# A change to a kernel

A Trainium2 kernel in Tile. Each change is traced through the code before it is run; then its result is given, and at the end why.

## The inputs

From the reference program:

~~~python
kernel_name = 'mk_gnn_preln_d1_gnn_r8_06bf6d'
_drawn_inputs = setup_inputs
def setup_inputs(seed: int=0):
    np.random.seed(seed)
    _w = jnp.asarray
    def _rec_inputs():
        import jax
        import jax.numpy as jnp
        _gk = jax.random.key(seed)
        x = -0.0003713 + 1 * jax.random.normal(jax.random.fold_in(_gk, 1), (12500, 256), jnp.float32)
        _s = jax.random.randint(jax.random.fold_in(_gk, 2), (100000,), 0, 12500, jnp.int32)
        _d = jax.random.randint(jax.random.fold_in(_gk, 3), (100000,), 0, 12500, jnp.int32)
        _loop = jnp.arange(12500, dtype=jnp.int32)
        src = jnp.concatenate([_s, _d, _loop])
        dst = jnp.concatenate([_d, _s, _loop])
        _o = jnp.argsort(dst, stable=True)
        src = src[_o]
        dst = dst[_o]
        edge_type_8 = jax.random.randint(jax.random.fold_in(_gk, 12), (212500,), 0, 8, jnp.int32)
        return (x, src, dst, edge_type_8)
    x, src, dst, edge_type_8 = _rec_inputs()
    def _L0_gnn_setup():
        import jax, jax.numpy as jnp
        import numpy as np
        N_NODES = 6250
        N_EDGES = 100000
        IN_FEAT = 256
        OUT_FEAT = 256
        NUM_RELS = 8
        ALPHA = 0.5
        key = jax.random.key(seed)
        k1, k2, k3, k4, k5, k6 = jax.random.split(key, 6)
        x = jax.random.normal(k1, (N_NODES, IN_FEAT), dtype=jnp.float32)
        edge_index = jax.random.randint(k2, (2, N_EDGES), 0, N_NODES, dtype=jnp.int64)
        edge_type = jax.random.randint(k3, (N_EDGES,), 0, NUM_RELS, dtype=jnp.int64)
        gain = float(np.sqrt(2.0))
        lim_w = gain * float(np.sqrt(6.0 / (IN_FEAT + OUT_FEAT)))
        weight = jax.random.uniform(k4, (NUM_RELS, IN_FEAT, OUT_FEAT), dtype=jnp.float32, minval=-lim_w, maxval=lim_w)
        loop_weight = jax.random.uniform(k5, (IN_FEAT, OUT_FEAT), dtype=jnp.float32, minval=-lim_w, maxval=lim_w)
        h_bias = jnp.zeros((OUT_FEAT,), dtype=jnp.float32)
        return {'edge_index': edge_index, 'x': x, 'edge_type': edge_type, 'weight': weight, 'h_bias': h_bias, 'loop_weight': loop_weight}
    _L0_gnn_all = _L0_gnn_setup()
    _L0_gnn_in = {k: v for k, v in _L0_gnn_all.items() if k in ('weight', 'h_bias', 'loop_weight')}
    del _L0_gnn_all
    return {'x': x, 'src': src, 'dst': dst, 'edge_type_8': edge_type_8, 'L0_gnn_weight': _L0_gnn_in['weight'], 'L0_gnn_h_bias': _L0_gnn_in['h_bias'], 'L0_gnn_loop_weight': _L0_gnn_in['loop_weight']}
def setup_inputs(seed=0):
    import zlib
    import numpy as np
    out = dict(_drawn_inputs(seed))
    spreads = {'L0_gnn_h_bias': (0.0, 0.31)}
    factors = {}
    for name, (base, spread) in spreads.items():
        noise = np.random.default_rng([zlib.crc32(name.encode()), seed]).standard_normal(out[name].shape)
        drawn = base * np.exp(spread * noise) if base else spread * noise
        out[name] = jnp.asarray(drawn.astype(out[name].dtype))
    for name, factor in factors.items():
        out[name] = (out[name] * factor).astype(out[name].dtype)
    return out
~~~

## The kernel

This version passes the check below. Parts that the changes do not touch are left out, as marked.

~~~python
import dataclasses
from contextlib import ExitStack
import concourse.bass as bass
import concourse.tile as tile
from concourse import mybir
from concourse.masks import make_identity, make_lower_triangular
from concourse._compat import with_exitstack
F32 = mybir.dt.float32
BF16 = mybir.dt.bfloat16
U8 = mybir.dt.uint8
I32 = mybir.dt.int32
AF = mybir.ActivationFunctionType
ALU = mybir.AluOpType
AX = mybir.AxisListType
PSUM = bass.MemoryType.PSUM
DRAM = bass.MemoryType.DRAM
SYNC_DEP = mybir.DependencyInfo(mybir.DependencyClass.Sync, mybir.DependencyReason.DATA)
DVE = mybir.EngineType.DVE
SP = mybir.EngineType.SP
ACT = mybir.EngineType.Activation
P = 128
EPS = 1e-5
# ... lines 23 to 29 stand in the diff
SHIFT = 7
LASTS = 22
PLACES = 32
TURNS = 256
NEAR = 8
WIN = 22
TAPER = 1
REACH = ((0, 13), (5, 17))
GROUP = 128
SLOTS = 6
CLEARED = 3
RING = GROUP * SLOTS
# ... lines 42 to 49 left out
CLOSE = 8
# ... lines 51 to 62 left out
PAIR = 2
# ... lines 64 to 69 left out
BATCH = 4
# ... lines 71 to 80 left out
ROOM = 5
SHARE = 1.15
OVERDUE = 24
REGS = 16
class Plan:
    def __init__(self, N, E):
        U = PAIR * P
        first = RAW * U
        self.parts = []
        if E > first:
            size = int((P * U - SPARE) * E / (E - N))
# ... lines 92 to 98 stand in the diff
        self.NT = NU * PAIR - (1 if self.EU <= P else 0)
        a = size / P if E > first else EDGES
        self.rate = N / E * a
# ... lines 102 to 108 stand in the diff
        self.starts = [0, *range(rest, N, GROUP)] if rest else list(range(0, N, GROUP))
        self.ends = self.starts[1:] + [N]
        self.NG = len(self.starts)
        self.last = [
            min([NU - 1, *(int((e + 2 - b) / a) + (g < self.NG - SOON) for a, b in self.low)])
            for g, e in enumerate(self.ends)]
        self.last[-1] = NU - 1
        self.first = [
            max(0, min(int((s - WIN - 2 - b) / a) for a, b in self.high) - 1) if s else 0
            for s in self.starts]
        self.blocks = [
            [k for k in range(1, NB)
# ... lines 121 to 128 stand in the diff
    E = src.shape[0]
    KC = D // P
    R = w.shape[2] // D
    with tc.tile_pool(name="gd", bufs=1, space=DRAM) as gd, \
            tc.tile_pool(name="gc", bufs=1) as gc, \
            tc.tile_pool(name="gs", bufs=1) as gs, \
            tc.tile_pool(name="gp", bufs=1, space=PSUM) as gp:
        hx = gd.tile([N * R, D], F32, name="hx")
        acc = gd.tile([N + P, D], F32, name="gacc")
        before = gc.tile([P, P], F32, name="before")
        make_lower_triangular(nc, before, val=1.0, diag=False)
        spare = gc.tile([P, 1], F32, name="spare")
        nc.gpsimd.iota(spare, pattern=[[0, 1]], base=N, channel_multiplier=1,
# ... lines 142 to 145 left out
        def at(a, start, n):
            return a[start : start + n] if isinstance(start, int) else a[bass.ds(start, n)]
        def nodes(d0, n):
            hr = gs.tile([P, D], F32, name="g_hr")
            nc.sync.dma_start(hr[:n], at(h32, d0, n))
            xr = gs.tile([P, D], F32, name="g_xr")
            nc.sync.dma_start(xr[:n], at(x, d0, n))
# ... lines 153 to 162 left out
            nc.sync.dma_start(at(acc, d0, n), xr[:n])
# ... lines 164 to 171 left out
            nc.sync.dma_start(
                at(hx.rearrange("(n r) d -> n r d", r=R), d0, n), hs[:n])
        def edges(e0, n):
            column = [[1, n], [1, 1]]
            c = {}
            for name, a in (("s", src), ("d", dst), ("t", etype)):
                i = gs.tile([P, 1], I32, name=f"g_{name}")
                nc.sync.dma_start(i[:n], at(a, e0, n).rearrange("(p q) -> p q", q=1))
# ... lines 180 to 182 left out
            nc.sync.dma_start(row[:n, :n], at(dst, e0, n).unsqueeze(0).to_broadcast([n, n]))
# ... lines 184 to 191 left out
            nc.vector.tensor_sub(away[:n], spare[:n], c["d"][:n])
# ... lines 193 to 209 left out
        for body, total in ((nodes, N), (edges, E)):
# ... lines 211 to 215 left out
        nc.sync.dma_start(out, acc[:N])
# ... lines 217 to 228 left out
):
    nc = tc.nc
    N, D = x.shape
    E = src.shape[0]
    R = weight.shape[0]
# ... lines 234 to 236 left out
    assert all(o + n <= WIN for o, n in REACH)
    assert KC * R * WIN <= 512
    plan = Plan(N, E)
    NT = plan.NT
    U = PAIR * P
    NU = plan.NU
    EU = plan.EU
    NB = plan.NB
    TB, SB = (R - 1).bit_length(), SHIFT
    assert R == 1 << TB and N << (TB + SB) < 1 << 24
    assert RAW <= P and RAW % REGS == 0 and WIDE - U < 1 << SB and BEFORE + EDGES < WIDE and PAIR * BEFORE <= WIDE - U
# ... lines 248 to 250 left out
    h32 = dram.tile([N, D], F32, name="h32")
    h32_bytes = h32.bitcast(U8).rearrange("n d -> (n d)").unsqueeze(0)
    const = ctx.enter_context(tc.tile_pool(name="const", bufs=1))
# ... lines 254 to 258 left out
    low = const.tile([P, NB], F32, name="low")
    high = const.tile([P, NB], F32, name="high")
    counts = const.tile([P, NB], F32, name="counts")
    line = const.tile([P, XG * GROUP], F32, name="line")
# ... lines 263 to 268 left out
    own = const.tile([P, 2], F32, name="own")
# ... lines 270 to 272 left out
    NK = -(-(N + plan.skew) // RING)
    wraps = const.tile([P, NK], F32, name="wraps")
    def row_of(u):
        return (0, u) if u < RAW else (1 + (u - RAW) // P, (u - RAW) % P)
    NARROWED = max(0, (row_of(NU - 1)[1] + 1 - TAPER) // PAIR * PAIR)
# ... lines 278 to 285 left out
    with ExitStack() as main:
# ... lines 287 to 292 left out
        small = main.enter_context(tc.tile_pool(name="small", bufs=4))
# ... lines 294 to 296 left out
        marks = main.enter_context(tc.tile_pool(name="marks", bufs=1))
        selves = main.enter_context(tc.tile_pool(name="selves", bufs=SLOTS + 1))
        types = main.enter_context(tc.tile_pool(name="types", bufs=2))
        ps_e = main.enter_context(tc.tile_pool(name="ps_e", bufs=1, space=PSUM))
        banks = [ps_e.tile([P, 512], F32, name=f"ps{i}") for i in range(BANKS)]
        ps_c = main.enter_context(tc.tile_pool(name="ps_c", bufs=1, space=PSUM))
        fixed = ps_c.tile([P, 512], F32, name="fixed")
        iota_f = fixed[:, :C]
        packed = fixed[:, C : C + WIDE].bitcast(I32)
        assert C + WIDE <= 512
        ps_d = main.enter_context(tc.tile_pool(name="ps_d", bufs=1, space=PSUM))
        pt = ps_d.tile([P, 512], F32, name="pt")
        ps_o = main.enter_context(tc.tile_pool(name="ps_o", bufs=1, space=PSUM))
        outs = [ps_o.tile([P, 2, D], F32, name=f"po{i}") for i in range(2)]
        msg, oh, offsets, kind = {}, {}, {}, {}
        firsts, stops, loops, marked, typed, gidx, col = {}, {}, {}, {}, {}, {}, {}
        added, zeroed, listed, finished = {}, {}, set(), set()
        single, fetches, stores = {}, {SP: [], ACT: []}, []
        counters = [tc.alloc_semaphore(f"rows{i}") for i in range(COUNTERS)]
        fetched, summed = {}, {}
        landings = [tc.alloc_semaphore(f"landed{i}") for i in range(LANDINGS)]
        landed = {}
        state = {"h32": None}
        runs = {}
        def in_run(kind, i, last):
            name, count = runs.get(kind, (None, 0))
            key = f"{kind}{count}"
            if last:
                if name is not None:
                    tc.declare_fence(i.ins, group=key)
                runs[kind] = (None, count + 1)
# ... lines 328 to 335 left out
        def fill_in(b):
            nat = filled_in[b] = natural()
            nat["spans"] = small.tile([P, 2], I32, name="spans")
            if b == NB - 1:
                rows_ = plan.parts[b - 1][2]
                for name in "std":
                    nc.vector.memset(nat[name][(rows_ - 1) // 64 * 64 :], N if name == "d" else 0)
                nc.vector.memset(nat["spans"][:, 1:2], N)
        def load_indices(b):
# ... lines 345 to 347 left out
            if b == 0:
                for name, a in (("s", src), ("d", dst), ("t", etype)):
                    nc.sync.dma_start(nat[name][:, :U], bass.AP(
                        tensor=a.tensor, offset=a.offset, ap=[[U, P], [1, U]]))
                return nat
            start, stop, rows_ = plan.parts[b - 1]
            half = rows_ // 2
            tail = b == NB - 1
            back = stop - (rows_ - half) * EDGES - BEFORE
            for name, a, more in (("s", src, 0), ("d", dst, 1), ("t", etype, 0)):
                for r, n, begin in ((0, half, start - BEFORE), (half, rows_ - half - tail, back)):
                    nc.sync.dma_start(nat[name][r : r + n, : WIDE + more], bass.AP(
                        tensor=a.tensor, offset=a.offset + begin, ap=[[EDGES, n], [1, WIDE + more]]))
                if tail:
                    begin = stop - EDGES - BEFORE
                    nc.sync.dma_start(
                        nat[name][rows_ - 1 : rows_, : E - begin],
                        a[begin:E].rearrange("(p q) -> p q", p=1))
# ... lines 366 to 370 left out
        def turned(got, cols, to):
# ... lines 372 to 376 left out
            return [lambda: shared(
                turn, [(2, lambda: nc.vector.tensor_copy(to(), pt[:, :U]))], wait=SETTLE)]
        def work_tile(got, name, tag, dtype=F32):
            got[name] = ep.tile(
                [P, U if tag == 3 else WIDE], dtype, tag=f"work{tag}", name=name)
            return got[name]
        def core(got, name):
            return got[name][:, BEFORE : BEFORE + EDGES]
# ... lines 385 to 390 left out
        def compacted(got, bit, bits, n):
            def step(k):
# ... lines 393 to 397 left out
            return [lambda k=k: step(k) for k in range(bits)]
        def sources(b, got):
            if b == 0:
                def copy():
                    nc.vector.tensor_copy(work_tile(got, "sf", 2)[:, :U], got["s"][:, :U])
                return [copy, *turned(
                    got, "sf", lambda: gidx.setdefault(b, idx.tile([P, U], I32, name="gidx")))]
# ... lines 405 to 407 left out
            def layout():
                start, stop, n = plan.parts[b - 1]
# ... lines 410 to 413 left out
                nc.vector.tensor_scalar(
                    steps[:, v], rank, float(EDGES - U), float(-BEFORE), op0=ALU.mult, op1=ALU.add)
                nc.vector.scalar_tensor_tensor(
                    steps[:, v], later[:, v], float((U - EDGES) * n), steps[:, v],
                    op0=ALU.mult, op1=ALU.add)
                nc.vector.tensor_scalar(
                    own[:, v], rank, float(half - 1), float(stop - start - n * EDGES),
                    op0=ALU.is_equal, op1=ALU.mult)
                nc.vector.tensor_scalar(own[:, v], own[:, v], float(EDGES), None, op0=ALU.add)
                if n < P:
                    beyond = small.tile([P, 1], F32, name="beyond")
                    nc.vector.tensor_scalar(
                        beyond, rank, float(n), float(-EDGES - 1), op0=ALU.is_ge, op1=ALU.mult)
                    nc.vector.tensor_tensor(own[:, v], own[:, v], beyond, op=ALU.add)
            def spans():
                start, stop, n = plan.parts[b - 1]
# ... lines 430 to 438 left out
                nc.vector.tensor_scalar(
                    got["again"], apart, float(n * U - (stop - start)), middle[:, v],
# ... lines 441 to 457 left out
            def unpacks():
                nc.vector.tensor_single_scalar(
                    work_tile(got, "from", 5, I32)[:, :U], packed[:, :U], TB + SB,
                    op=ALU.logical_shift_right)
                nc.vector.tensor_scalar(
                    work_tile(got, "sf", 2)[:, :U], got["from"][:, :U], 0.0, float(N - 1),
                    op0=ALU.max, op1=ALU.min)
                nc.vector.tensor_single_scalar(
                    work_tile(got, "rest", 3, I32)[:, :U], packed[:, :U], (1 << (TB + SB)) - 1,
# ... lines 467 to 469 left out
            return [rises, *([layout] if fresh else []), spans, stays, shifts, codes, packs, *compacted(got, TB, SB, WIDE), unpacks,
                    *turned(got, "sf", lambda: gidx.setdefault(b, idx.tile([P, U], I32, name="gidx"))),
                    *kept_sources(b, got)]
        def last_edges(b, got):
# ... lines 474 to 477 left out
                    work_tile(got, "same", 5)[:, :EDGES], core(got, "s"), core(got, "d"),
                    op=ALU.is_equal)
            def ends():
# ... lines 481 to 483 left out
            def ours():
                got["ends"] = small.tile([P, 1], F32, name="number")
# ... lines 486 to 501 left out
                stops[b] = small.tile([P, 1], F32, name="ends")
                nc.vector.tensor_tensor(stops[b], firsts[b], got["ends"], op=ALU.add)
# ... lines 504 to 512 left out
            def begins():
                at = work_tile(got, "at", 0, I32)[:, :LASTS]
# ... lines 515 to 524 left out
        def columns(b, got):
# ... lines 526 to 528 left out
            def bases():
                if b == 0:
                    got["first"] = got["d"][:, 0:1]
                else:
# ... lines 533 to 535 left out
                    got["first"] = small.tile([P, 1], F32, name="first")
                    nc.vector.tensor_tensor(got["first"], up, got["from_"], op=ALU.add)
                got["base"] = small.tile([P, 1], F32, name="base")
                nc.vector.tensor_scalar(
                    got["base"], got["first"], low[:, b : b + 1], high[:, b : b + 1],
                    op0=ALU.max, op1=ALU.min)
            def plain():
                nc.vector.tensor_scalar(
                    work_tile(got, "col", 2)[:, :U], got["d"][:, :U], got["base"], None,
# ... lines 545 to 555 left out
            def plain_typed():
                nc.vector.scalar_tensor_tensor(
                    got["col"][:, :U], got["col"][:, :U], float(R), got["t"][:, :U],
# ... lines 559 to 564 left out
            def plain_sum():
                nc.vector.memset(counts[:, b : b + 1], 0.0)
                nc.vector.tensor_reduce(
                    counts[:RAW, b : b + 1], got["there"][:RAW, :U], AX.X, ALU.add)
            def offs():
                off = small.tile([P, 1], F32, name="off")
                nc.vector.tensor_tensor(off, got["from_"], got["base"], op=ALU.subtract)
                got["add"] = small.tile([P, PAIR], F32, name="add")
                for i, (_, o, _) in enumerate(halves):
# ... lines 574 to 577 left out
            def fits():
                fit = got["fit"] = small.tile([P, 1], F32, name="fit")
                nc.vector.scalar_tensor_tensor(
                    core(got, "stay"), line[:, :EDGES], got["own"], core(got, "stay"),
                    op0=ALU.is_lt, op1=ALU.mult, accum_out=fit)
                nc.vector.tensor_scalar(
                    fit, fit, got["ends"], got["own"], op0=ALU.add, op1=ALU.is_equal)
                far = small.tile([P, 4], F32, name="far")
                checks = [(got["again"], 0, U)]
                nc.vector.tensor_tensor(far[:, 0:1], got["first"], got["base"], op=ALU.subtract)
# ... lines 588 to 591 left out
                checks += [(far[:, i : i + 1], least, greatest) for i, least, greatest in (
                    (0, 0, WIN), (1, -NEAR, WIN), (2, 0, WIDE - U), (3, 0, WIDE - U))]
# ... lines 594 to 598 left out
            def there():
                nc.vector.tensor_scalar(
                    work_tile(got, "there", 1)[:, :U], line[:, :U], got["again"], None, op0=ALU.is_ge)
            def moved():
                work_tile(got, "col", 2)
                for i, (h, _, _) in enumerate(halves):
                    nc.vector.tensor_scalar(
                        got["col"][:, h], got["rest"][:, h], got["add"][:, i : i + 1], 0.0,
                        op0=ALU.add, op1=ALU.max)
            def to():
                for i, (h, _, n) in enumerate(halves):
# ... lines 610 to 614 left out
            def final():
                nc.vector.tensor_tensor(
                    got["col"][:, :U], got["col"][:, :U], got["there"][:, :U], op=ALU.mult)
            def valid():
                got["valid"] = small.tile([P, 1], F32, name="valid")
                nc.vector.scalar_tensor_tensor(
                    got["there"][:, :U], got["col"][:, :U], 0.0, got["there"][:, :U],
                    op0=ALU.is_gt, op1=ALU.mult, accum_out=got["valid"])
            def all_():
                nc.vector.scalar_tensor_tensor(
                    got["valid"], got["ends"], float(LASTS), got["valid"], op0=ALU.min, op1=ALU.add)
                nc.vector.tensor_tensor(
                    counts[:, b : b + 1], got["valid"], got["fit"], op=ALU.mult)
            if b == 0:
                return [
                    *kept_sources(b, got), bases, plain, plain_from, plain_to, plain_typed, plain_final, plain_sum, *turned(
                        got, "col", lambda: col.setdefault(b, cols.tile([P, U], F32, name="cols")))]
            return [bases, offs, fits, there, moved, to, final, valid, all_,
                    *turned(got, "col", lambda: col.setdefault(b, cols.tile([P, U], F32, name="cols")))]
# ... lines 634 to 653 left out
        def verdict(got):
# ... lines 655 to 659 left out
            def differs():
                nc.vector.tensor_scalar(flag, pt[0:1, 0:1], float(E), None, op0=ALU.not_equal)
# ... lines 662 to 666 left out
        done = {"norm": 0, "weights": False, "late": [], "tile": None, "free": 0, "step": False}
        def shared(first, then, ready=lambda: True, wait=0):
            if done["tile"] is None:
                first()
# ... lines 671 to 673 left out
            jobs.append((first, list(then), ready, done["tile"] + wait, done["step"]))
        def advance(t):
            if active:
                at, f, _ = active[0]
                if t is None and writes:
                    writes.pop(0)[2]()
                elif (t is None or at <= t) and not writes:
                    active.pop(0)
                    f()
                    if not active:
                        done["free"] = done["tile"] + ROOM
                return
            for k, (first, then, ready, at, of_step) in enumerate(jobs):
                if ready() and (t is None or max(at, done["free"]) <= t):
                    jobs.pop(k)
                    first()
                    active.extend((done["tile"] + d, f, of_step) for d, f in then)
                    return
        def step():
            while held():
                advance(None)
            done["step"] = True
            background.pop(0)[1]()
            done["step"] = False
        def held():
            return any(j[-1] for j in active) or any(j[-1] for j in jobs)
        def prepare(b):
# ... lines 701 to 706 stand in the diff
            k = min(XG, (N - d) // P)
            pieces += [(d, k, P)] if k else []
            if (N - d) // P < XG and (N - d) % P:
                pieces.append((d + k * P, 1, N - d - k * P))
        def rows_of(a, i):
            d, k, n = pieces[i]
            return a[d : d + k * n].rearrange("(k p) d -> p k d", p=n)
        bunch = []
        def moments(rows_, n, then, begun=None):
            if not bunch:
                bunch.append(small.tile([P, 2 * BATCH, 6], F32, name="stats") if begun is None else begun)
# ... lines 718 to 721 left out
            for row in rows_:
# ... lines 723 to 725 left out
                bunch.append(([row], n, None))
            bunch.append(([], n, then))
        def moments_by_scalar(stats, rows_, first):
            n = len(rows_)
            slots = stats[:, first : first + n, :]
            nc.vector.memset(slots, 0.0)
            for k, row in enumerate(rows_):
                nc.scalar.activation(
                    unused, row, AF.Identity, scale=1.0 / D, accum_out=slots[:, k, 1:2])
            for k, row in enumerate(rows_):
# ... lines 736 to 739 left out
        def close():
            if not bunch:
                return []
            stats, parts = bunch[0], bunch[1:]
            bunch.clear()
            rows_ = [(row, n) for r, n, _ in parts for row in r]
# ... lines 746 to 758 left out
            def after():
# ... lines 760 to 762 left out
                for j, (row, n) in enumerate(rows_):
                    nc.scalar.activation(
                        row, row, AF.Relu, bias=shift[:n, j : j + 1], scale=rstd[:n, j : j + 1])
                for _, _, then in parts:
# ... lines 767 to 770 left out
        def load_rows(i):
            if i < len(pieces):
                _, k, n = pieces[i]
                j = i % STAGED - ROWS
                if j < 0:
                    xts[i] = rowp.tile([P, XG, D], F32, tag="rows", name="xt")
                else:
                    xts[i] = w.rearrange("p c (a k d) -> p (c a) k d", k=XG, d=D)[:, j, :, :]
                nc.sync.dma_start(xts[i][:n, :k, :], rows_of(x, i))
        def norm_rows(i):
            d, k, n = pieces[i]
            xt = xts.pop(i)
            def rest():
# ... lines 784 to 786 left out
            moments([xt[:n, j, :] for j in range(k)], n, rest)
# ... lines 788 to 793 left out
        def filled(t):
            _, half, _ = place_of(t)
            return min(P, EU - half * P) if t // PAIR == NU - 1 and NB > 1 else P
        def single_rows(t):
            return ((t == NT - 1 or in_turn(t) and t + 2 * NEAR < NT)
                    and state["h32"] is not None and t // QUAD * QUAD >= state["h32"] + LATE + AHEAD)
        def begin_fetch(t):
# ... lines 801 to 803 left out
            for r, n, name in SOURCES:
                engine = SP if name == "SP" else ACT
                fetches[engine].append((
                    done["tile"] + HOLD,
                    lambda r=r, n=n, engine=engine: load_sources(t, r, n, engine)))
        def gather(t):
# ... lines 810 to 817 left out
            if single_rows(t) and t not in fetched and t - done["tile"] >= FAR:
# ... lines 819 to 821 left out
            at = i * P + u
            n = filled(t)
            of = direct[:, i : i + 1] if t < PAIR else gidx[b][:, at : at + 1]
# ... lines 825 to 835 left out
        def goal(t):
            lead = max(NEXT, AHEAD - max(0, t - NARROW) // SLOPE)
            lead = min(lead, max(CLOSE, (NT - t) // ENDING))
            return min(t + lead + 1, STARTED + STEEP * (t // PAIR * PAIR))
        def load_sources(t, r0, count, engine):
            b, _, u = place_of(t)
            _, vals = nc.values_load_multi_w_load_instructions(
                single[b][u : u + 1, r0 : r0 + count], engines=[engine],
                min_val=0, max_val=(N - 1) * D * 4,
# ... lines 845 to 847 left out
            def fetch_row(i, v):
# ... lines 849 to 853 left out
                if i == 0 and k >= COUNTERS:
                    tc.add_manual_dep(
                        j.ins, summed[k - COUNTERS], SYNC_DEP, reason="counter is at rest")
            for i, v in reversed(list(enumerate(vals))):
                fetches[engine].insert(0, (0, lambda i=i, v=v: fetch_row(i, v)))
        def fetch(n):
            for list_ in fetches.values():
                for _ in range(n):
                    if list_ and list_[0][0] <= done["tile"]:
# ... lines 863 to 880 left out
        def load_offsets(u0):
            n = min(REGS, NU - u0)
            b, q = row_of(u0)
            _, vals = nc.values_load_multi_w_load_instructions(
                place[b][0:1, q : q + n], engines=[DVE], min_val=0, max_val=RING - 1,
                skip_runtime_bounds_check_because="clamped to the ring where it is computed")
            for i, v in enumerate(vals):
                offsets[u0 + i] = v
        def edge_sums(at):
            final = NT % PAIR == 0 and at >= NT - PAIR and NT - 1 in fetched
            t = 2 * NT - PAIR - 1 - at if final else at
            m, o = msg.pop(t), oh.pop(t)
            if at % PAIR == 0:
# ... lines 894 to 896 left out
            i = at % PAIR
            b, half, _ = place_of(t)
            first, width = (R * n for n in reach_of(t))
            end = at == NT - 1 or i == PAIR - 1
            free = added.get(t // PAIR - BANKS)
# ... lines 902 to 910 left out
            for c in range(KC):
                j = nc.tensor.matmul(
                    ps[:, c, first : first + width], m[:used, c * P : (c + 1) * P], o[:used, :width],
# ... lines 914 to 920 left out
                else:
                    in_run("sums", j, (end or final) and (c == KC - 1 or at == NT - 1))
# ... lines 923 to 931 left out
        def add_sums(u, ps):
            empty = []
            for g in range(1, plan.NG):
                if plan.first[g] == u:
                    while plan.first[g] and (g, "slot") not in zeroed:
                        advance(None)
                    empty += [zeroed.pop(k) for k in [k for k in zeroed if k[0] == g]]
            at = offsets.pop(u)
            ps = ps.rearrange("p c (d r) -> p c r d", r=R)
            for c in [slice(0, KC)] if u < NU - 1 else [slice(c, c + 1) for c in range(KC)]:
                a = acc[:, c, :, bass.ds(at, WIN)]
# ... lines 943 to 945 left out
                added[u] = added[u, c.start] = i.ins
                for j in empty:
                    tc.add_manual_dep(i.ins, j.name, SYNC_DEP, reason="columns are empty")
        def slot(g):
            return (plan.starts[g] + plan.skew) % RING, plan.ends[g] - plan.starts[g]
        def clear(g):
# ... lines 952 to 954 left out
            zeroed[g, "slot"] = i.ins
        def turn_nodes(g, pool):
            n = plan.ends[g] - plan.starts[g]
            pst = pt[:, : KC * P].rearrange("p (c d) -> p c d", c=KC)
            def turn():
                rows_ = got["h", g // XG][:, g % XG, :]
# ... lines 961 to 967 left out
        def begin(g):
            s0, n = slot(g)
            q = g // XG
            o = plan.starts[g] - plan.starts[XG * q]
            turn, keep, pst = turn_nodes(g, selves)
            def own(r):
                of = typed[q][:, o : o + n].unsqueeze(1).to_broadcast([P, KC, n])
                i = nc.vector.scalar_tensor_tensor(
                    acc[:, :, r, s0 : s0 + n], of, float(r + 1), pst[:, :, :n],
                    op0=ALU.is_equal, op1=ALU.mult)
                in_run("own", i, r == R - 1)
                if r == R - 1:
                    zeroed[g, "slot"] = i.ins
            def write():
# ... lines 982 to 988 stand in the diff
            for k, b in enumerate(plan.blocks[q]):
                m = marks.tile([P, 2, XG * GROUP], BF16, tag=f"mark{k}", name="mark")
                for i, edge in enumerate((firsts[b], stops[b])):
                    in_run("marks", nc.vector.tensor_scalar(
                        m[:, i, :], line, edge, float(-plan.starts[XG * q]),
                        op0=ALU.subtract, op1=ALU.is_ge), b == plan.blocks[q][-1] and i == 1)
                marked[q].append((b, m))
        def find_types(q):
            def find():
                parts = [(b, m, i) for b, m in marked.pop(q) for i in range(2)]
                for b, m, i in parts:
                    in_run("types", nc.tensor.matmul(
                        pt[: PLACES + LASTS], loops[b][:, i, :], m[:, i, :],
                        start=(b, m, i) == parts[0], stop=(b, m, i) == parts[-1]),
                        (b, m, i) == parts[-1])
            def kinds_of():
                of = marks.tile([P, 2, XG * GROUP], BF16, tag="mark0", name="of")
                nc.vector.tensor_tensor(
                    of[:LASTS, 0, :].rearrange("p (h n) -> p h n", n=TURNS),
                    pt[PLACES : PLACES + LASTS, :].rearrange("p (h n) -> p h n", n=TURNS),
                    line[PLACES : PLACES + LASTS, :TURNS].unsqueeze(1).to_broadcast(
                        [LASTS, XG * GROUP // TURNS, TURNS]), op=ALU.is_equal)
                nc.vector.tensor_tensor(
                    of[:LASTS, 1, :], of[:LASTS, 0, :], pt[:LASTS, :], op=ALU.mult)
                marked[q] = of[:LASTS, 1, :]
            shared(find, [(2, kinds_of)])
            def spread():
                nc.tensor.matmul(pt, ones_b[:LASTS], marked.pop(q), start=True, stop=True)
            def types_of():
                typed[q] = types.tile([P, XG * GROUP], BF16, name="types")
                nc.vector.tensor_copy(typed[q], pt)
            shared(spread, [(1, types_of)], lambda: q in marked, wait=SETTLE)
        got = {}
        def shorts(q):
            return int(plan.ends[XG * q] - plan.starts[XG * q] < P)
        def load_groups(name, table, q):
            if XG * q >= plan.NG:
                return
            groups = list(range(XG * q, min(plan.NG, XG * (q + 1))))
            rows_ = got[name, q] = rowp.tile([P, XG, D], F32, tag="rows", name=f"{name}r")
            short = shorts(q)
            for g in groups[:short]:
                n = plan.ends[g] - plan.starts[g]
                nc.sync.dma_start(rows_[:n, g % XG, :], table[plan.starts[g] : plan.ends[g]])
            if groups[short:]:
                nc.sync.dma_start(
                    rows_[:, short : len(groups), :],
                    table[plan.starts[groups[short]] : plan.ends[groups[-1]]].rearrange(
                        "(k p) d -> p k d", p=P))
        def group_ahead(g):
            q, k = divmod(g, XG)
            def load(q):
                load_groups("x", x, q)
                if q < plan.typed:
                    load_groups("h", h32, q)
# ... lines 1044 to 1050 stand in the diff
                work.append((0.4, turned_nodes))
            if k == XG - 2:
                work.append((0.0, lambda: load(q + 1)))
            return work
        def wrap(g):
            i = nc.vector.tensor_add(
                acc[:, :, :, 0:WIN], acc[:, :, :, 0:WIN], acc[:, :, :, RING : RING + WIN])
            tc.add_manual_dep(i.ins, added[plan.last[g - 1]].name, SYNC_DEP, reason="sums complete")
            nc.vector.memset(acc[:, :, :, RING : RING + WIN], 0.0)
        def behind(i):
            tc.add_manual_dep(i.ins, latest["unit"], SYNC_DEP, reason="behind the last edges")
        def group_work(g):
            d0 = plan.starts[g]
            s0, n = slot(g)
            first_dep = set()
            final = plan.NG - 1 if plan.NG > SLOTS + 1 else None
            def biased(g):
                q, k = divmod(g, XG)
                n = plan.ends[g] - plan.starts[g]
                rows_ = got["x", q]
                nc.vector.tensor_add(rows_[:n, k, :], rows_[:n, k, :], outs[g % 2][:n, 1, :])
            def product(r, c, g=g):
                n = plan.ends[g] - plan.starts[g]
                if (r, c) == (R, 0):
                    while g == final and final - 2 not in finished:
                        late.pop(0)[1]()
                    got["out", g] = outs[g % 2][:, 0, :]
                if r == R:
                    while ("self", g) not in got:
                        advance(None)
# ... lines 1081 to 1087 left out
                if (r, c) == (R, 0) and g < 2:
                    tc.add_manual_dep(i.ins, done["bias"], SYNC_DEP, reason="one engine at a time")
                if r < R and c not in first_dep:
                    first_dep.update(range(KC) if g != final else [c])
                    of = added[plan.last[g]] if g != final else added[plan.last[g], c]
                    tc.add_manual_dep(i.ins, of.name, SYNC_DEP, reason="sums complete")
            def finish():
                finished.add(g)
                q, k = divmod(g, XG)
# ... lines 1097 to 1100 left out
                if final is not None and g != final and done["tile"] >= NT - HELD:
                    alone = rows_[:n, k, :]
                    stores.append((NT, lambda: nc.sync.dma_start(out[d0 : d0 + n], alone)))
                elif XG * (q + 2) >= plan.NG:
                    alone = rows_[:n, k, :]
                    stores.append((done["tile"] + STORE, lambda: nc.sync.dma_start(out[d0 : d0 + n], alone)))
                elif n < P:
                    nc.sync.dma_start(out[d0 : d0 + n], rows_[:n, k, :])
                elif k == XG - 1:
                    first = plan.starts[XG * q + shorts(q)]
                    to, of = out[first : d0 + n].rearrange("(k p) d -> p k d", p=P), rows_[:, shorts(q) :, :]
                    stores.append((done["tile"] + STORE, lambda: nc.sync.dma_start(to, of)))
                b = g + SLOTS
                q, k = divmod(b, XG)
                if b == XG * plan.typed:
# ... lines 1116 to 1124 stand in the diff
                        load_groups("h", h32, q + 1)
                    if k == XG - 2 and q >= plan.typed:
                        mark(q + 1)
                    if k == XG - 1 and q >= plan.typed:
                        find_types(q + 1)
            def last():
                done["late"].append((done["tile"] + REST, finish))
            def sooner(g):
                return final is not None and g > final - LOOPS
            if sooner(g + PAIR) and g + PAIR <= final:
                ended = finish
                def finish():
                    ended()
                    now = done["tile"]
                    for c in range(KC):
                        queue.append((now, now, 0.55, lambda c=c: product(R, c, g + PAIR)))
            work = []
            for r in ([] if sooner(g) else [R]) + list(range(R)):
                for c in range(KC):
                    work.append((0.55, lambda r=r, c=c: product(r, c)))
            if g == final:
                work = [(0.55, lambda r=r, c=c: product(r, c)) for c in range(KC) for r in range(R)]
            work.append((0.0, last))
            if final is not None and g == final - 1:
                work.append((0.0, lambda: biased(final)))
            return work
        with tc.manual_schedule():
            load = prepare(0)
            direct = const.tile([P, PAIR], I32, name="direct")
            with nc.allow_non_contiguous_dma(reason="one unit's indices, a column a tile"):
                nc.scalar.dma_start(direct, src[:U].rearrange("(i p) -> p i", p=P))
# ... lines 1156 to 1159 left out
            iota_i = marks.tile([P, XG * GROUP], I32, tag="mark0", name="iota_i")
            nc.gpsimd.iota(iota_i, pattern=[[1, XG * GROUP]], base=0, channel_multiplier=0)
            tid = small.tile([P, NB], I32, name="tid")
            nc.gpsimd.iota(tid[:, 0:1], pattern=[[0, 1]], base=0, channel_multiplier=1)
            nc.gpsimd.iota(tid[:, 1:], pattern=[[P, NB - 1]], base=RAW, channel_multiplier=1)
# ... lines 1165 to 1178 left out
            for bound, lines in ((low, plan.low), (high, plan.high)):
                whole = small.tile([P, NB], I32, name="whole")
                f = small.tile([P, NB], F32, name="bound_f")
                nc.vector.tensor_scalar(f, tid, *lines[0], op0=ALU.mult, op1=ALU.add)
                for a, b in lines[1:]:
# ... lines 1184 to 1186 left out
                nc.vector.tensor_scalar(
                    whole, f, 0.0, float(max(0, N - WIN)), op0=ALU.max, op1=ALU.min)
# ... lines 1189 to 1197 left out
            for i, (o, n) in enumerate(REACH):
# ... lines 1199 to 1213 left out
            for g in range(min(CLEARED, plan.NG)):
                clear(g)
            background += [(4 * (g - CLEARED), lambda g=g: clear(g))
                           for g in range(CLEARED, min(SLOTS, plan.NG))]
            def load_weights():
                bias_in = got["bias"] = rowp.tile([P, XG, D], F32, tag="rows", name="biasr")[:, 0, :]
# ... lines 1220 to 1226 left out
            def scale_weights():
                for o in outs:
                    i = nc.vector.tensor_copy(o[:, 1, :], got["bias"])
                done["bias"] = i.ins.name
# ... lines 1231 to 1233 left out
                done["weights"] = True
            def norms_end(t):
                state["h32"] = t + AHEAD
                load_weights()
                background.append((t + 6, scale_weights))
                background.sort(key=lambda a: a[0])
            def blocks_ahead(t):
                for b in range(1, NB):
                    if b == NB - 1 > 1 and t == PAIR * (RAW + P * (b - 1)) - PREP - SOONER:
                        fill_in(b)
                    if t == max(0, PAIR * (RAW + P * (b - 1)) - PREP):
                        for k, f in enumerate(prepare(b) if b > 1 else ahead):
                            if b > 1 or k:
                                background.append((t + ((LOADED if b > 1 else EARLY) + k if k else 0), f))
# ... lines 1248 to 1251 left out
            def batch(t, n=BATCH):
                done["scaled"] = t + n
# ... lines 1254 to 1263 left out
            def issue(t):
# ... lines 1265 to 1268 left out
                while queue and (budget > 0 and t >= queue[0][0] or t >= queue[0][1]):
# ... lines 1270 to 1274 left out
            late = done["late"]
            next_group = 0
            load_offsets(0)
            done["norm"] = FIRST
            for t in range(0, 2 * BATCH, BATCH):
                after += batch(t)
                while len(after) > 1:
# ... lines 1282 to 1284 left out
            for t in range(NT):
                done["tile"] = t
                if t + FAR >= gathered and single_rows(t + FAR):
                    begin_fetch(t + FAR)
                while gathered < min(NT, goal(t)):
                    gather(gathered)
                    gathered += 1
                while t < NT - HELD and stores and stores[0][0] <= t:
# ... lines 1293 to 1299 left out
                if t % BATCH == BATCH - 1:
                    if done["norm"] < len(pieces):
                        after = batch(t + 1 + BATCH)
                    elif done["scaled"] <= t + 1 + 2 * BATCH:
                        after = batch(done["scaled"], 2 * BATCH)
                        after.append(lambda t=done["scaled"]: begin_batch(t))
                elif done["norm"] < len(pieces):
                    for i in range(1 if NT > 400 else 20):
                        if done["norm"] < len(pieces):
                            norm_rows(done["norm"])
                            done["norm"] += 1
                            if t % BATCH % 2 or NT <= 400 or done["norm"] == len(pieces):
                                after += close()
                    if NT <= 400:
                        for f in after:
                            f()
                        after = []
                    if done["norm"] == len(pieces):
                        for f in after:
                            f()
                        after = []
                        norms_end(t)
# ... lines 1322 to 1329 stand in the diff
                    credit -= 0.83
                advance(t)
                while writes and credit > 0:
                    _, cost, f = writes.pop(0)
                    credit -= cost
                    f()
                if active:
                    advance(t)
                if not active:
                    advance(t)
                while (background and background[0][0] <= t and not held()
                       and (credit > 0 or background[0][0] <= t - OVERDUE)):
                    step()
# ... lines 1343 to 1345 left out
                if t % PAIR == PAIR - 1 or t == NT - 1:
                    waiting.append((t // PAIR, ps))
                while waiting and (len(waiting) > LAG or t >= NT - SOON * PAIR):
                    u, ps = waiting.pop(0)
                    add_sums(u, ps)
                    while (next_group < plan.NG and plan.last[next_group] <= u
                           and (done["weights"] or (NT <= 400 and done["norm"] == len(pieces)))):
                        g = next_group
                        while background and NT <= 400:
                            step()
                        until = PAIR * (plan.first[g + SLOTS] - 3) - REST if g + SLOTS < plan.NG else NT - 1
                        ready = t + max(0, min(DELAY, NT - 1 - t - 2 * DELAY))
                        if g >= plan.NG - SOON:
                            ready = t + (g < plan.NG - 1)
                        until = max(ready, min(until, ready + int(GROUP / plan.rate * PAIR)))
                        if g >= plan.NG - SOON:
                            until = min(until, ready + DELAY)
                        if g + 1 < plan.NG and (g + 1) % SLOTS == 0:
# ... lines 1364 to 1366 left out
                        if g + 1 < plan.NG:
                            work[-8:-8] = group_ahead(g + 1)
                        for c, f in work:
                            queue.append((ready, until, c, f))
# ... lines 1371 to 1373 left out
            while background:
                step()
            while held():
                advance(None)
            while stores:
                behind(stores.pop(0)[1]())
            state["general"] = nc.values_load(flag[0:1, 0:1], min_val=0, max_val=1)
            while queue or late:
# ... lines 1382 to 1385 left out
                while stores:
# ... lines 1387 to 1390 left out
def kernel(**inputs):
# ... lines 1392 to 1398 left out
    for name in _INS:
        a = _np.ascontiguousarray(inputs[name])
        arrays[f"in_{name}_dram"] = a
        args.append(nc.dram_tensor(f"in_{name}_dram", a.shape, _mybir.dt.from_np(a.dtype), kind="ExternalInput").ap())
    shape = tuple(inputs["x"].shape)
    args.append(nc.dram_tensor("out_0_dram", shape, _mybir.dt.float32, kind="ExternalOutput").ap())
# ... lines 1405 to 1408 left out
~~~

## The check

Each version is built for the chip and then run in the instruction-level simulator with its race detector on. The run must end, and the outputs must be finite and agree with the reference within bounds. A version can fail by a data race, a semaphore race, a deadlock, NaN or inf, wrong values, a read of memory that it has not written, or a refusal by the build. The simulator fills memory that was never written with NaN and refuses most reads of bytes that still belong to an earlier tile. Tile gives a tile its slot at its first write; tiles of one tag take their slots in the order in which the code first writes them, while other ready work may be reordered; a deadlock over slots is found when the kernel is built.

## Change 1, to the kernel above

~~~diff
--- before.py
+++ after.py
@@ -23,7 +23,7 @@
 ALPHA = 0.5
 XG = 4
 EDGES = 272
-RAW = 80
+RAW = 64
 SPARE = 42
 BEFORE = 32
 WIDE = 336
@@ -92,7 +92,9 @@
             whole = -(-(E - first) // size) - 1
             self.parts = [(first + k * size, first + (k + 1) * size, P) for k in range(whole)]
             at = first + whole * size
-            self.parts.append((at, E, -(-int((E - at) * (E - N) / E + SPARE) // U)))
+            rest, spare = (E - at) * (E - N) / E, SPARE * ((E - at) / size) ** 0.5
+            self.parts.append((at, E, -(-int(rest + spare) // U)))
+            assert spare - 1 <= self.parts[-1][2] * U - rest <= U - spare
         self.NU = NU = RAW + sum(n for _, _, n in self.parts) if E > first else -(-E // U)
         self.EU = U if E > first else E - (NU - 1) * U
         self.NB = NB = 1 + len(self.parts)
@@ -102,7 +104,8 @@
         s = 6.5 * (E / 4) ** 0.5 + EDGES
         lines = [(U, 0), (a, first - RAW * a)]
         last = (1.05 * a, 1.05 * (first - RAW * a) - 0.05 * E - 0.8 * EDGES + s)
-        self.low = [(a * N / E, (b - s) * N / E) for a, b in [*lines, last]]
+        begin = (0.95 * a, 0.95 * (first - RAW * a) - 0.8 * EDGES + s)
+        self.low = [(a * N / E, (b - s) * N / E) for a, b in [*lines, last, begin]]
         self.high = [(a * N / E, (b + s) * N / E) for a, b in lines]
         rest = N % GROUP if N > GROUP else 0
         self.skew = GROUP - rest if rest else 0
@@ -121,8 +124,11 @@
              if max(a * (RAW + P * (k - 1)) + b for a, b in self.low) <= e + NEAR
              and max(a * min(NU - 1, RAW + P * k - 1) + b for a, b in self.high) + WIN + LASTS + 2 >= s]
             for s, e in zip(self.starts[::XG], self.starts[XG::XG] + [N])]
-        self.typed = min([q for q, b in enumerate(self.blocks) if b], default=len(self.blocks))
-        assert XG * self.typed >= SLOTS
+        reach = max(a * RAW + b for a, b in self.low)
+        self.own = min([g for g, e in enumerate(self.ends) if reach <= e + NEAR], default=self.NG)
+        self.typed = -(-self.own // XG)
+        assert self.own >= SLOTS or self.NG <= SLOTS
+        assert not any(self.blocks[: self.own // XG])
 def general_path(tc, x, src, dst, etype, bias, out, h32, w, wl, ident):
     nc = tc.nc
     N, D = x.shape
@@ -701,6 +707,7 @@
             got = {}
             return [
                 lambda: got.update(load_indices(b)), *sources(b, got), *last_edges(b, got),
+                *([begin_mixed] if b == 1 and plan.own < XG * plan.typed else []),
                 *columns(b, got), *places(b, got), *(verdict(got) if b == NB - 1 else [])]
         pieces = []
         for d in range(0, N, XG * P):
@@ -982,7 +989,15 @@
                 for r in range(R):
                     writes.append((g, 0.42, lambda r=r: own(r)))
             shared(turn, [(2, write), (2, keep)], lambda: q in typed)
+        def begin_mixed():
+            done["step"] = False
+            mark(plan.typed - 1)
+            find_types(plan.typed - 1)
+            for g in range(plan.own, XG * plan.typed):
+                begin(g)
         def mark(q):
+            while marked:
+                advance(None)
             while any(b not in listed for b in plan.blocks[q]):
                 step()
             marked[q] = []
@@ -1044,7 +1059,7 @@
             work = []
             if g == 0:
                 work.append((0.0, lambda: load(0)))
-            if q < plan.typed:
+            if g < plan.own:
                 def turned_nodes():
                     turn, keep, _ = turn_nodes(g, early)
                     shared(turn, [(2, keep)])
@@ -1116,9 +1131,9 @@
                     mark(q)
                     find_types(q)
                 if b < plan.NG:
-                    if q < plan.typed:
+                    if b < plan.own:
                         clear(b)
-                    else:
+                    elif q >= plan.typed:
                         begin(b)
                 if q + 1 >= plan.typed and XG * (q + 1) < plan.NG:
                     if k == max(XG // 4, SLOTS - XG * q):
@@ -1322,8 +1337,8 @@
                 if t % QUAD == 2 and t + LEAD + QUAD - 2 < NT:
                     onehots(t + LEAD + QUAD - 2)
                     credit -= 0.89
-                if t % (PAIR * REGS) == 0 and t // PAIR + REGS < NU:
-                    load_offsets(t // PAIR + REGS)
+                if (t + CLOSE) % (PAIR * REGS) == 0 and t // PAIR + CLOSE // 2 < NU:
+                    load_offsets(t // PAIR + CLOSE // 2)
                 ps = edge_sums(t)
                 while late and late[0][0] <= t:
                     late.pop(0)[1]()
~~~

### Trace

**1. The hunks in order.**
- H1: `RAW` 80 to 64. Touches `first`, `parts`, `NU`, `row_of`, the `tid` iota, `counts[:RAW]` and the `prepare(b)` times.
- H2: the tail part's row count uses a smaller spare, with a new assert.
- H3: a fourth line `begin` in `plan.low`. Feeds `last`, `blocks` and the `low` tile.
- H4: new `plan.own`; `typed` is derived from it; two asserts.
- H5: `begin_mixed` joins `prepare(1)` after `last_edges`.
- H6: `begin_mixed` calls `mark`, `find_types`, `begin`; `mark` gains `while marked: advance(None)`. Touches tags `mark{k}`, `types`, `selves`, bank `pt`, `acc`.
- H7: the early turn is chosen by `g < plan.own`.
- H8: in `finish`, `clear` and `begin` are chosen by `own` and `typed`.
- H9: `load_offsets` is issued 8 tiles ahead, not 32.

**2. H1, H2 in numbers.** N=12500, E=212500, U=256, first=16384. size=int(32726×1.0625)=34771. 196116/34771=5.64, so whole=5 and at=190239. E−at=22261, rest=20951.5, spare=42×√0.6402=33.6. Rows: ceil(20985/256)=82. 82×256−rest=40.5, inside [32.6, 222.4], so the assert holds. NB=7, NU=64+640+82=786, NT=1572. `RAW % REGS == 0` holds with 64 and 16, so no group of 16 offsets crosses a block edge.

**3. H3.** a=271.65, s=6.5×230.5+272=1770.2, N/E=1/17, first−RAW·a=−1001.5. The low lines are (15.06, −104.1), (15.98, −163.0), (16.78, −699.7) and the new (15.18, −68.8). At u=64 they give 859.6, 859.6, 374 and 902.8.

Is 902.8 still a lower bound? Unit 64 begins near edge 16384, node 964. Random edges per node have variance about 16, so the spread at node 964 is √(964×16)=124 edges, about 7 nodes. The margin of 61 nodes is 8 such spreads. At u=0 the new line is negative and `max 0` clamps it. At u=30 it gives 387 against about 452. It meets line two at u=118: 1722 against about 1827. The `low` loop runs `for a, b in lines[1:]`, which takes a fourth line; its body (1184 to 1186) is left out.

**4. H4.** rest=84, skew=44, starts 0, 84, 212, …; ends[g]=84+128g. reach=902.8 ≤ e+8 first holds at ends[7]=980 (ends[6]=852 fails). own=7, typed=2, and 7 ≥ 6. `blocks[:1]`: q=0 ends at 468, and 902.8 > 476, so it is empty. Both asserts pass. blocks[1] (468 to 980) is [1], since block 2 has low 15.98×192−163=2905. Block 1 begins no earlier than node 895 by the bound, and group 6 ends at 852, so groups 0 to 6 need no typed self rows.

**5. When `begin_mixed` runs.** 7 < 8, so it is listed. It marks q=1 and begins g=7 only. `prepare(1)` starts at max(0, 128−PREP); PREP and EARLY are left out, as is the line that fills `listed`. `firsts[1]` belongs to `sources`, and `stops[1]` and `loops[1]` to `last_edges`, placed just before it. If block 1 were not yet listed, `mark` would call `step()` on later entries; with `done["step"] = False` and no held job that would only move `columns` forward. Setting the flag false also makes the new jobs ordinary ones, so `held()` does not block on them.

**6. Slot of group 7.** slot(7)=(852+44)%768=128, n=128, the slot of group 1 ((84+44)=128). `own(r)` overwrites `acc[:, :, r, 128:256]`. In the kernel before, `begin(b)` came from `finish` of g=b−6, after that group's products had read the slot. Now `begin(7)` comes from a background step. Is group 1 finished by then?

last[1]=min int((214−b)/a)+1: 318.1/15.06=21, 377/15.98=23, 282.8/15.18=18, so 19, tile about 39 plus LAG. Its work is queued with until = 2×(first[7]−3)−REST. The high lines are (15.06, 104.1) and (15.98, 45.2); first[7]=min(int(723.9/15.06)=48, int(782.8/15.98)=48)−1=47, so until ≤ 88−REST, and ≤ ready+16. But groups are released only when `done["weights"]`, set 6 tiles after `norms_end`. With 25 pieces at three per four tiles, that is near tile 40 less FIRST. So group 1 is traced between about tile 40 and 88.

The writes of group 7 need `q in typed`, the end of a chain: `sources` steps, `last_edges`, marks, `find`, `kinds_of`, `spread`, `types_of`, turn. Its start depends on PREP and EARLY. The entry is `writes.append((g, 0.42, …))`, and no printed line gates it on `g − SLOTS in finished`. If `own` is traced before the products of group 1, the slot's sums are overwritten, or group 1's adds land on group 7's values, giving wrong finite values. The adds use `bass.ds(at, WIN)` and rely on manual deps, so an early `own` could also be unordered against them. The timing that decides this rests on constants left out.

**7. Deadline on the other side.** At u=47, tile 94 plus LAG, `add_sums` loops `while … (7, "slot") not in zeroed: advance(None)`. `finish` of group 1 has b=7: `b < plan.own` false, `q >= plan.typed` false (1 < 2), so neither `clear` nor `begin` runs. Only `begin_mixed` supplies the key, and `advance` does not pop `background`. It must therefore have run before about tile 94, else the trace spins. Block 1's gather indices are needed at tile 128 less the gather lead, and they come from `sources`, just ahead in the same list. That places `begin_mixed` in a window of roughly 50 to 94, overlapping group 1's window of 40 to 88.

**8. Rows for the turn.** `turn` reads `got["h", 1][:, 3, :]`. `load(1)` is queued by `group_ahead(2)` (k=XG−2), and `q < plan.typed` loads "h". That is inside group 1's queued work, at `work[-8:-8]`, before its last 8 items. A turn traced before it would raise a KeyError, so a build that succeeds has group 1's products nearly all traced before the turn, and so all its adds. The remaining 7 products have the deadline ready+16, while the writes are set for 2 tiles after the turn. This narrows step 6 considerably without closing it. `group_ahead(7)` now skips its early turn, `keep` from `begin` supplies ("self", 7).

**9. `mark` overlap.** `finish` of group 2 has b=8=XG×typed and calls `mark(2)`. `while marked: advance(None)` drains q=1 first: `find` pops, `kinds_of` refills and `spread` pops. In the two tiles between `find` and `kinds_of` the dict is empty, so `mark(2)` could allocate `mark0` before `of`; `find` has already read the first tile, and the scheduling order of group 2's finish against this is not fixed by printed lines. `types` has bufs=2, holding typed[1] and typed[2].

**10. H9.** Loads fall at t=24 (u0=12+4=16), 56 (32), 120 (64, block 1 row 0), 376 (192), last t=1560 (u0=784 < 786, n=2). u0=0 is loaded up front. Each load precedes its use at tile 2·u0 plus LAG. `place[b]` is read 24 tiles closer to its use than before, which gives `places(1)` room to tile 120.

**11. Weighing.** Asserts, bounds and offset loads close by arithmetic. No fault is certain on the printed lines. The riskiest new access is `own` writing `acc[..., 128:256]` for group 7 with no gate on group 1. It is largely held back by `rows_ = got["h", g // XG]`, loaded only within group 1's work, and Tile orders the static reads before the write once traced. A build failure or overwrite from timing remains possible. The forecast is a pass.

Verdict before the run: it passes the check (chance of passing: 57 in 100).

### Result

The version deadlocked.

~~~text
DeadlockException: Deadlock detected!
Tile of_2158 (needed by I-2159, InstTensorTensor from kernel.py::1021) is waiting for a slot of tag 'mark0' of pool 'marks' (bufs=1); all of that tag's slots are held by mark_2137.
If the tiles on a line above must be live at the same time, raise bufs= for their tag or give some of them another tag.
  line 1420, in kernel: with _tile.TileContext(nc) as tc:
~~~

## Trying a fix

Step 9 found it: in the gap after `find` pops, the next `mark` lets `mark_2137` take the one `mark0` slot before `of_2158`. The drain itself stops there, once `find` empties `marked`. The repair tried here keeps the entry until `spread` pops it.

~~~diff
--- before.py
+++ after.py
@@ -1011,5 +1011,5 @@
         def find_types(q):
             def find():
-                parts = [(b, m, i) for b, m in marked.pop(q) for i in range(2)]
+                parts = [(b, m, i) for b, m in marked[q] for i in range(2)]
                 for b, m, i in parts:
                     in_run("types", nc.tensor.matmul(
~~~

`kinds_of` replaces the kept list, and `advance` starts no job while it is active, so `spread` cannot pop the list early. The next `mark` now drains through `kinds_of` and `spread`, both users of `of`. Tracing reached the end of the context, so no missing row stopped it. The forced drain shifts some trace order, and the ungated overwrite of group 7's slot from step 6 may still show. A pass is more likely than not. Chance of passing: 77 in 100.

The patched version passed the check.

The pass bears out that keeping the entry until `spread` pops it closes the cycle. It does not show which group `mark_2137` belonged to, nor which order of calls reached the gap. The patch cures the fault and gives up no part of the change; it only makes the drain run to its intended end. It was not run on a chip, and the forecast's risk on group 7's slot did not show.

## Why change 1 failed

The rule that decides the case is the check's own: tiles of one tag are first written in code order, and `marks` has `bufs=1`. The later `mark0` tile is freed only after its own `find`, which writes `pt`, and `kinds_of` of the earlier q must read `pt` first.

Before the change there was neither `begin_mixed` nor the guard. The first `mark` ran at `b == XG * plan.typed`, the next two groups later, and from there `mark(q + 1)` ran once per four groups, in the same `finish` as `begin(4q + 2)`. That `begin` only queues its job, so it does not by itself show that `q` is in `typed`; the spacing of the groups likely protected these lines.

On a chip. The build stops while the instructions are being ordered, so no program exists and nothing reaches a chip.

The trace in hindsight. Step 9 stood on the fault and left it: "`find` has already read the first tile". It assumed that freeing the first mark tile was enough, and never asked who frees the second. It also took `while marked` to drain the whole chain, although a loop on that dict ends as soon as `find` empties it. Whether another `mark` lands in the gap rests on constants left out, but steps 6 and 7 had already put `begin_mixed` in a window that overlaps the work of group 1, and group 2 comes next. Step 11 dropped the item and ranked `own` on group 7's slot first.

That second suspicion is untouched by the repair, and the patched version passed the simulator. Step 8 overstates: the last 8 items are 7 products plus `last`, as its own "remaining 7 products" says, so 11 of 18 products precede `load(1)`, not "nearly all". Step 6 counts 25 pieces, but the last 212 rows make two pieces (128 and 84), so there are 26; that moves its estimate by little more than a tile.

To carry over. When a change adds or moves a caller of a staged job that allocates twice from a `bufs=1` tag, check that the guard stays true through every stage, including between a `pop` and the later refill. If a new tile of the tag can be written in that gap, follow who frees it and whether that reader waits on the blocked tile.
